# A change to a kernel

A Trainium2 kernel in Tile. Each change is traced through the code before it is run; then its result is given, and at the end why.

## The inputs

From the reference program:

~~~python
kernel_name = 'mk_cond_resid_d2_seqx_r2_6e4bb0'
_drawn_inputs = setup_inputs
def setup_inputs(seed: int=0):
    np.random.seed(seed)
    _w = jnp.asarray
    def _rec_inputs():
        import jax
        import jax.numpy as jnp
        _rk = jax.random.key(seed)
        x = -1.528e-05 + 0.9999 * jax.random.normal(jax.random.fold_in(_rk, 1), (128, 128, 512), jnp.float32)
        _lenS = 128 - jax.random.randint(jax.random.fold_in(_rk, 7), (128,), 0, max(1, 128 // 4) + 1, jnp.int32)
        _lenS2 = 128 - jax.random.randint(jax.random.fold_in(_rk, 8), (128,), 0, max(1, 128 // 4) + 1, jnp.int32)
        cond_1024 = -0.00608245 + 1.00131 * jax.random.normal(jax.random.fold_in(_rk, 11), (128, 512), jnp.float32)
        return (x, cond_1024)
    x, cond_1024 = _rec_inputs()
    def _L0_cond_setup():
        import jax, jax.numpy as jnp
        import numpy as np
        LATENT = 512
        key = jax.random.key(seed)
        k1, k2, k3, k4 = jax.random.split(key, 4)
        B, T, D = (64, 256, LATENT)
        h_t = jax.random.normal(k1, (B, D), dtype=jnp.float32)
        z = jax.random.normal(k2, (B, T, D), dtype=jnp.float32)
        bound = 1.0 / np.sqrt(2 * D)
        W = jax.random.uniform(k3, (D, 2 * D), minval=-bound, maxval=bound, dtype=jnp.float32)
        b = jax.random.uniform(k4, (D,), minval=-bound, maxval=bound, dtype=jnp.float32)
        alpha = jnp.full((D,), 0.1, dtype=jnp.float32)
        return {'h_t': h_t, 'z': z, 'W': W, 'b': b, 'alpha': alpha}
    _L0_cond_all = _L0_cond_setup()
    _L0_cond_in = {k: v for k, v in _L0_cond_all.items() if k in ('W', 'b', 'alpha')}
    del _L0_cond_all
    def _L1_cond_setup():
        import jax, jax.numpy as jnp
        import numpy as np
        N, T, D, H = (64, 256, 512, 512)
        key = jax.random.key(seed)
        k1, k2, k3, k4 = jax.random.split(key, 4)
        x = jax.random.normal(k1, (N, T, D), dtype=jnp.float32)
        h0 = jax.random.normal(k2, (N, H), dtype=jnp.float32)
        Wx = jax.random.normal(k3, (D, H), dtype=jnp.float32) / jnp.sqrt(jnp.float32(D))
        Wh = jax.random.normal(k4, (H, H), dtype=jnp.float32) / jnp.sqrt(jnp.float32(H))
        b = jnp.zeros((H,), dtype=jnp.float32)
        return {'x': x, 'h0': h0, 'Wx': Wx, 'Wh': Wh, 'b': b}
    _L1_cond_all = _L1_cond_setup()
    _L1_cond_in = {k: v for k, v in _L1_cond_all.items() if k in ('Wx', 'Wh', 'b')}
    del _L1_cond_all
    return {'x': x, 'cond_1024': cond_1024, 'L0_cond_W': _L0_cond_in['W'], 'L0_cond_b': _L0_cond_in['b'], 'L0_cond_alpha': _L0_cond_in['alpha'], 'L1_cond_Wx': _L1_cond_in['Wx'], 'L1_cond_Wh': _L1_cond_in['Wh'], 'L1_cond_b': _L1_cond_in['b']}
def setup_inputs(seed=0):
    import zlib
    import numpy as np
    out = dict(_drawn_inputs(seed))
    spreads = {'L0_cond_alpha': (0.10000000149011612, 0.6), 'L1_cond_b': (0.0, 0.1)}
    factors = {'L0_cond_b': 26.719}
    for name, (base, spread) in spreads.items():
        noise = np.random.default_rng([zlib.crc32(name.encode()), seed]).standard_normal(out[name].shape)
        drawn = base * np.exp(spread * noise) if base else spread * noise
        out[name] = jnp.asarray(drawn.astype(out[name].dtype))
    for name, factor in factors.items():
        out[name] = (out[name] * factor).astype(out[name].dtype)
    return out
~~~

## The kernel

This version passes the check below.

~~~python
from contextlib import ExitStack
import concourse.bass as bass
import concourse.tile as tile
from concourse import mybir
from concourse._compat import with_exitstack
F32 = mybir.dt.float32
AF = mybir.ActivationFunctionType
ALU = mybir.AluOpType
@with_exitstack
def kernel_body(
    ctx: ExitStack,
    tc: tile.TileContext,
    x: bass.AP,
    cond: bass.AP,
    w0: bass.AP,
    b0: bass.AP,
    alpha: bass.AP,
    wx1: bass.AP,
    wh1: bass.AP,
    b1: bass.AP,
    out: bass.AP,
):
    nc = tc.nc
    N, T, D = x.shape
    P = 128
    C = D // P
    Q = 4
    S = 32
    G = 4
    H = G // 2
    NG = T // G
    AHEAD = 2 * G
    LAG = 2 * G + 1
    assert N == P and D == Q * C * S and T % G == 0
    const = ctx.enter_context(tc.tile_pool(name="const", bufs=1))
    xpool = ctx.enter_context(tc.tile_pool(name="xpool", bufs=5))
    opool = ctx.enter_context(tc.tile_pool(name="opool", bufs=3))
    tpool = ctx.enter_context(tc.tile_pool(name="tpool", bufs=5))
    spool = ctx.enter_context(tc.tile_pool(name="spool", bufs=1))
    cpool = ctx.enter_context(tc.tile_pool(name="cpool", bufs=1))
    hpool = ctx.enter_context(tc.tile_pool(name="hpool", bufs=2))
    work = ctx.enter_context(tc.tile_pool(name="work", bufs=2))
    psum = ctx.enter_context(tc.tile_pool(name="psum", bufs=1, space=bass.MemoryType.PSUM))
    plan = []
    def at(time, fn, *args):
        plan.append((time, len(plan), fn, args))
    STATE, PRODUCT, DEEP = 3.57, 1.73, 1.56
    OUTER = 1, 5, 6, 3, 7, 2, 4
    def shares(t):
        g, k = divmod(t, G)
        if t < 5:
            return {3: [(0, 1, OUTER[5:6])], 4: [(0, 1, OUTER[6:])]}.get(t, [])
        said = (
            [(1, g - 2, OUTER[4:])], [(0, g + 1, OUTER[:4])],
            [(0, g + 1, OUTER[4:])], [(1, g - 1, OUTER[:4])],
        )[k]
        return [x for x in said if 0 <= x[1] < NG]
    start, clock = [], 24.3
    for t in range(T + LAG + 4):
        start.append(clock)
        layers = (t < T) + (t >= LAG)
        busy = STATE * layers + (STATE + 0.6 if t < G - 1 else 0.0)
        for layer, g, which in shares(t):
            busy += (DEEP if layer == 0 and g > 1 else PRODUCT) * len(which)
        clock += max(busy, STATE + (3.0 if t < T else 0.7))
    x_in = {}
    x_view = x.rearrange("(a i) t (q r) -> t q i a r", i=S, q=Q)
    o_view = out.rearrange("(a i) t (q r) -> t q i a r", i=S, q=Q)
    both = (nc.sync, nc.scalar)
    def load_x(t, engines=(nc.sync,)):
        x_in[t] = xpool.tile([P, C, P], F32, tag="x", name=f"x_{t}")
        for q in range(Q):
            engines[q % len(engines)].dma_start(out=x_in[t][q * S : (q + 1) * S], in_=x_view[t, q])
    def store(t, o):
        for q in range(Q):
            engine = both[q % 2] if t == T - 1 else nc.sync
            engine.dma_start(out=o_view[t, q], in_=o[q * S : (q + 1) * S])
    w_in = {}
    def load_w0(h, name):
        view = w0.rearrange("(a i) (h q r) -> h q i a r", i=S, h=2, q=Q)[h]
        tile_ = tpool.tile([P, C, G, P], F32, tag="T", name=f"{name}_in")
        w_in[name] = tile_.rearrange("p a m r -> p (a m) r")
        for q in range(Q):
            both[q % 2].dma_start(out=w_in[name][q * S : (q + 1) * S], in_=view[q])
    def load_w1(w, name):
        view = w.rearrange("(q c j) n -> q j c n", q=Q, c=C)
        tile_ = tpool.tile([P, C, G, P], F32, tag="T", name=f"{name}_in")
        w_in[name] = tile_.rearrange("p c m r -> p c (m r)")
        for q in range(Q):
            nc.sync.dma_start(out=w_in[name][q * S : (q + 1) * S], in_=view[q])
    rows = const.tile([S, 3, S], F32, tag="rows", name="rows")
    turned = const.tile([S, 3, S], F32, tag="turned", name="turned")
    per_feature = const.tile([P, 3, C], F32, tag="per_feature", name="per_feature")
    leak = const.tile([P, C], F32, tag="leak", name="leak")
    cond_in = work.tile([P, C, P], F32, tag="s", name="cond_in")
    condT = const.tile([P, C, P], F32, tag="condT", name="condT")
    def load_small():
        nc.gpsimd.memset(rows, 0.0)
        for i, v in enumerate((b0, alpha, b1)):
            nc.gpsimd.dma_start(
                out=rows[: Q * C, i], in_=v.rearrange("(a j) -> a j", j=S)
            )
        cond_view = cond.rearrange("(a i) (q r) -> q i a r", i=S, q=Q)
        for q in range(Q):
            nc.gpsimd.dma_start(out=cond_in[q * S : (q + 1) * S], in_=cond_view[q])
    def small_vectors():
        nc.vector.transpose(turned, rows)
        for q in range(Q):
            nc.vector.tensor_copy(
                per_feature[q * S : (q + 1) * S], turned[:, :, q * C : (q + 1) * C]
            )
        nc.vector.tensor_scalar(leak, per_feature[:, 1], -1.0, 1.0, ALU.mult, ALU.add)
    def from_natural(dst, src):
        nc.vector.transpose(
            dst.rearrange("p c (a i) -> p c a i", i=S), src.rearrange("p a (c j) -> p c a j", j=S)
        )
    def to_natural(dst, src):
        nc.vector.transpose(
            dst.rearrange("p a (c j) -> p c a j", j=S), src.rearrange("p c (a i) -> p c a i", i=S)
        )
    def transpose_w0(w_T, name, kc):
        nc.vector.transpose(
            w_T[:, kc].rearrange("p m (q i) -> p m q i", i=S),
            w_in[name].rearrange("p (q m) (c j) -> p c m q j", q=Q, j=S)[:, kc],
        )
    def permute_w1(w_P, name, kc):
        nc.scalar.copy(
            w_P[:, kc].rearrange("p m (q j) -> p m q j", q=Q),
            w_in[name][:, kc].rearrange("p (q m j) -> p m q j", q=Q, m=C),
        )
    PAIRS = {
        "left": {1: (0, 0), 2: (0, 1), 4: (1, 1)}, "right": {1: (0, 0), 2: (1, 0), 3: (1, 1)},
    }
    SUM = {5: 0, 6: 1, 7: 2, 3: 3}
    COMBINATION = {5: 0, 6: 1, 7: 2, 4: 3}
    def sums(eng, out, a, which):
        one, two, op = {
            5: (lambda: a(1, 0), lambda: a(1, 1), ALU.add),
            6: (lambda: out(0), lambda: a(0, 0), ALU.subtract),
            7: (lambda: a(0, 0), lambda: a(1, 0), ALU.subtract),
            3: (lambda: a(0, 1), lambda: out(1), ALU.subtract),
        }[which]
        eng.tensor_tensor(out(SUM[which]), one(), two(), op)
    def combinations(eng, out, b, which):
        one, two = {
            5: (lambda: b(0, 1), lambda: b(0, 0)),
            6: (lambda: b(1, 1), lambda: out(0)),
            7: (lambda: b(1, 1), lambda: b(0, 1)),
            4: (lambda: b(1, 0), lambda: out(1)),
        }[which]
        eng.tensor_tensor(out(COMBINATION[which]), one(), two(), ALU.subtract)
    banks = {}
    def bank(tag, name):
        banks[tag] = psum.tile([P, 4, P], F32, tag=tag, name=f"{tag}_{name}")
    class Layer:
        X, V, V2 = "B0", "B1", "A1"
        def __init__(self, name):
            self.name = name
            self.S, self.kept, self.pre, self.state = {}, {}, {}, {}
            self.w = const.tile([P, C, C, P], F32, tag=f"w{name}", name=f"w{name}")
            self.wh = const.tile([P, C, C, P], F32, tag=f"wh{name}", name=f"wh{name}")
            self.wc = const.tile([P, 4, 2, 2, P], F32, tag=f"wc{name}", name=f"wc{name}")
        def block(self, k, n):
            return self.w[:, 2 * k : 2 * k + 2, 2 * n : 2 * n + 2, :]
        def combine_weights(self, which, eng):
            combinations(eng, lambda j: self.wc[:, j], self.block, which)
        def act(self, g, i, k):
            return ring[g][:, 2 * k : 2 * k + 2, H * i : H * i + H, :]
        def add_up(self, g, which):
            if which == 5:
                self.S[g] = spool.tile(
                    [P, 4, 2, H, P], F32, tag=f"s{self.name}", name=f"s{self.name}_{g}"
                )
            sums(nc.gpsimd, lambda j: self.S[g][:, j], lambda i, k: self.act(g, i, k), which)
        def left(self, g, i):
            return self.S[g][:, SUM[i]] if i in SUM else self.act(g, *PAIRS["left"][i])
        def right(self, i):
            return self.wc[:, COMBINATION[i]] if i in COMBINATION else self.block(*PAIRS["right"][i])
        def multiply(self, g, i, tag, first):
            if first:
                bank(tag, f"{self.name}_{g}_{i}")
            ps = banks[tag].rearrange("p (m h) b -> p m (h b)", m=2)
            a, w = self.left(g, i), self.right(i)
            for m in range(2):
                for c in range(2):
                    nc.tensor.matmul(
                        ps[:, m], w[:, c, m, :], a[:, c],
                        start=first and m == 0 and c == 0, stop=c == 1, skip_group_check=True,
                    )
        def evacuate(self, dst, tag, half):
            for m in range(2):
                f = 2 * half + m
                nc.scalar.activation(
                    dst[:, 2 * m : 2 * m + 2], banks[tag][:, 2 * m : 2 * m + 2], AF.Identity,
                    bias=per_feature[:, 2, f : f + 1],
                )
        def keep(self, g, i, tag, half):
            s = spool.tile([P, 4, P], F32, tag=f"k{self.name}_{i}", name=f"k{self.name}_{g}_{i}")
            self.evacuate(s, tag, half)
            self.kept[i] = s
        def result(self, g, i, half):
            self.pre[g, i, half] = cpool.tile(
                [P, 4, P], F32, tag=f"c{self.name}_{i}{half}", name=f"c{self.name}_{g}_{i}{half}"
            )
            return self.pre[g, i, half]
        def add(self, g, i, half, tag, kept):
            nc.vector.tensor_tensor(self.result(g, i, half), banks[tag], self.kept[kept], ALU.add)
        def last(self, g, tag):
            self.evacuate(self.result(g, 1, 0), tag, 0)
        def products(self, g, which, time):
            X, V, V2 = self.X, self.V, self.V2
            plan_of = {
                1: (X, True, self.keep, (g, "p1", X, 0)),
                5: (V, True, self.keep, (g, "p5", V, 1)),
                6: (X, False, self.keep, (g, "u2", X, 1)),
                3: (V, False, self.add, (g, 0, 1, V, "u2")),
                7: (X, False, self.add, (g, 1, 1, X, "p5")),
                2: (V2, True, self.add, (g, 0, 0, V2, "p1")),
                4: (X, False, self.last, (g, X)),
            }
            for i in which:
                tag, first, fn, args = plan_of[i]
                at(time, self.multiply, g, i, tag, first)
                time += PRODUCT
                at(time + 0.05, fn, *args)
            return time
        def from_inputs(self, t, half):
            g, k = divmod(t, G)
            return self.pre[g, k // H, half][:, k % H :: H]
        def state_bank(self, t, half):
            self.state[t, half] = psum.tile(
                [P, 2, P], F32, tag=f"r{half}{self.name}", name=f"r{half}{self.name}_{t}"
            )
            return self.state[t, half]
        def seed(self, t, half):
            nc.scalar.copy(self.state_bank(t, half), self.from_inputs(t, half))
        def state_product(self, t, half, h):
            alone = (t, half) not in self.state
            ps = self.state_bank(t, half) if alone else self.state[t, half]
            for m in range(2):
                for c in range(C):
                    nc.tensor.matmul(
                        ps[:, m], self.wh[:, c, 2 * half + m, :], h[t - 1][:, c],
                        start=alone and m == 0 and c == 0, stop=c == C - 1, skip_group_check=True,
                    )
    INNER = 1, 2, 6, 3, 7, 4, 5
    class DeepLayer(Layer):
        X, V, V2 = "A0", "B0", "B0"
        def __init__(self, name):
            super().__init__(name)
            self.wi = const.tile([P, 2, 4, 4, P], F32, tag=f"wi{name}", name=f"wi{name}")
            self.inner, self.parts = {}, {}
        def combine_inner(self, kind, which, eng):
            out = self.wi[:, kind]
            if kind == 0:
                w = self.w.rearrange("p (k a) (n b) f -> p a b k n f", a=2, b=2)
                out = out.rearrange("p (k n) j f -> p j k n f", k=2)
                combinations(eng, lambda j: out[:, j], lambda a, b: w[:, a, b], which)
            else:
                combinations(eng, lambda j: out[:, :, j], lambda a, b: self.wc[:, :, a, b], which)
        def add_up_inner(self, g, kind, which, eng):
            if kind == 0 and which == 5:
                self.inner[g] = spool.tile([P, 2, 4, 4, P], F32, tag="inner", name=f"inner_{g}")
            out = self.inner[g][:, kind]
            if kind == 0:
                x = ring[g].rearrange("p (k a) (i b) n -> p b a i k n", a=2, b=2)
                out = out.rearrange("p (i k) j n -> p j i k n", i=2)
                sums(eng, lambda j: out[:, j], lambda b, a: x[:, b, a], which)
            else:
                sums(eng, lambda j: out[:, :, j], lambda b, a: self.S[g][:, :, a, b], which)
        def left_inner(self, g, outer, i):
            if outer in SUM:
                if i in SUM:
                    return self.inner[g][:, 1, SUM[outer], SUM[i]]
                b, a = PAIRS["left"][i]
                return self.S[g][:, SUM[outer], a, b]
            row, col = PAIRS["left"][outer]
            if i in SUM:
                return self.inner[g][:, 0, 2 * row + col, SUM[i]]
            b, a = PAIRS["left"][i]
            return ring[g][:, 2 * col + a, 2 * row + b]
        def right_inner(self, outer, i):
            if outer in COMBINATION:
                o = COMBINATION[outer]
                if i in COMBINATION:
                    return self.wi[:, 1, o, COMBINATION[i]]
                return self.wc[(slice(None), o) + PAIRS["right"][i]]
            k, n = PAIRS["right"][outer]
            if i in COMBINATION:
                return self.wi[:, 0, 2 * k + n, COMBINATION[i]]
            a, b = PAIRS["right"][i]
            return self.w[:, 2 * k + a, 2 * n + b]
        def multiply_deep(self, g, outer, tag, first):
            for n, i in enumerate(INNER):
                part, place = divmod(n, 4)
                if first and place == 0:
                    bank(f"{tag}{part}", f"{self.name}_{g}_{outer}")
                nc.tensor.matmul(
                    banks[f"{tag}{part}"][:, place], self.right_inner(outer, i),
                    self.left_inner(g, outer, i),
                    start=first and place == 0, stop=True, skip_group_check=True,
                )
        def halves(self, tag, other):
            return ((banks[f"{tag}0"], other[:, 0:4]), (banks[f"{tag}1"][:, 0:3], other[:, 4:7]))
        def keep_deep(self, g, i, tag):
            self.kept[i] = spool.tile([P, 7, P], F32, tag=f"k{self.name}_{i}", name=f"k{self.name}_{g}_{i}")
            for ps, s in self.halves(tag, self.kept[i]):
                nc.scalar.copy(s, ps)
        def part(self, g, i, half, fresh):
            if fresh:
                self.parts[g, i] = cpool.tile(
                    [P, 2, 7, P], F32, tag=f"c{self.name}_{i}", name=f"c{self.name}_{g}_{i}"
                )
            return self.parts[g, i][:, half]
        def add_deep(self, g, i, half, tag, kept):
            c = self.part(g, i, half, half == 1)
            k = self.kept[kept]
            for (ps, out), (_, s) in zip(self.halves(tag, c), self.halves(tag, k)):
                nc.vector.tensor_tensor(out, ps, s, ALU.add)
        def last_deep(self, g, tag):
            for ps, out in self.halves(tag, self.part(g, 1, 0, False)):
                nc.scalar.copy(out, ps)
        def products_deep(self, g, which, time):
            plan_of = {
                1: ("A", True, self.keep_deep, (g, "p1", "A")),
                5: ("B", True, self.keep_deep, (g, "p5", "B")),
                6: ("A", False, self.keep_deep, (g, "u2", "A")),
                3: ("B", False, self.add_deep, (g, 0, 1, "B", "u2")),
                7: ("A", False, self.add_deep, (g, 1, 1, "A", "p5")),
                2: ("B", True, self.add_deep, (g, 0, 0, "B", "p1")),
                4: ("A", False, self.last_deep, (g, "A")),
            }
            for i in which:
                tag, first, fn, args = plan_of[i]
                at(time, self.multiply_deep, g, i, tag, first)
                time += DEEP
                at(time + 0.05, fn, *args)
            return time
        def evacuate(self, dst, tag, half):
            nc.scalar.copy(dst, banks[tag])
        def result(self, g, i, half):
            return self.part(g, i, half, half == 1)[:, 0:4]
        def gather(self, t, eng):
            g, k = divmod(t, G)
            c = self.parts[g, k // H]
            if k % H == 0:
                p1_p5 = c[:, :, 0:7:6]
                eng.tensor_tensor(c[:, :, 2:4], c[:, :, 2:4], p1_p5, ALU.add)
            else:
                eng.tensor_tensor(c[:, :, 4], c[:, :, 4], c[:, :, 2], ALU.add)
        def bank_of(self, t):
            self.state[t] = psum.tile([P, 2, 4, P], F32, tag="ra", name=f"ra_{t}")
            return self.state[t][:, :, 0:2]
        def seed_deep(self, t):
            g, k = divmod(t, G)
            c = self.parts[g, k // H]
            out = self.bank_of(t)
            if g == 1:
                nc.scalar.copy(out, c[:, :, k % H : 4 : H])
            elif k % H == 0:
                nc.vector.tensor_tensor(out, c[:, :, 0:3:2], c[:, :, 1:4:2], ALU.add)
            else:
                u3 = c[:, :, 4:5].broadcast_to([P, 2, 2, P])
                nc.vector.tensor_tensor(out, c[:, :, 5:7], u3, ALU.add)
        def state_product(self, t, half, h):
            for m in range(2):
                for c in range(C):
                    nc.tensor.matmul(
                        self.state[t][:, half, m], self.wh[:, c, 2 * half + m, :], h[t - 1][:, c],
                        start=False, stop=c == C - 1, skip_group_check=True,
                    )
        def input_product(self, t):
            g, k = divmod(t, G)
            ps = self.bank_of(t)
            for c in range(C):
                for m in range(C):
                    nc.tensor.matmul(
                        ps[:, m // 2, m % 2], self.w[:, c, m, :], ring[g][:, c, k],
                        start=c == 0 and m % 2 == 0, stop=False, skip_group_check=True,
                    )
    L0, L1 = DeepLayer("a"), Layer("b")
    ring = {}
    h0, h1, s0 = {-1: condT}, {-1: condT}, {}
    two = (slice(0, 2), slice(2, 4))
    def prepare_x(t):
        g, k = divmod(t, G)
        if k == 0:
            ring[g] = tpool.tile([P, C, G, P], F32, tag="T", name=f"T_{g}")
        from_natural(ring[g][:, :, k, :], x_in.pop(t))
    def at_of(t):
        g, k = divmod(t, G)
        return ring[g][:, :, k]
    def gate0(t, i):
        if i == 0:
            s0[t] = work.tile([P, C, P], F32, tag="s", name=f"s_{t}")
            h0[t] = hpool.tile([P, C, P], F32, tag="h0", name=f"h0_{t}")
        for m in range(2):
            f = 2 * i + m
            nc.scalar.activation(
                s0[t][:, f], L0.state[t][:, i, m], AF.Sigmoid, bias=per_feature[:, 0, f : f + 1]
            )
    def mix0(t, i):
        s = s0[t]
        nc.vector.tensor_tensor(s[:, two[i]], s[:, two[i]], at_of(t)[:, two[i]], ALU.mult)
        for m in (2 * i, 2 * i + 1):
            nc.vector.scalar_tensor_tensor(
                s[:, m], h0[t - 1][:, m], leak[:, m : m + 1], s[:, m], ALU.mult, ALU.add
            )
    def tanh0(t, i):
        nc.scalar.activation(h0[t][:, two[i]], s0[t][:, two[i]], AF.Tanh)
    def residual(t, i, h):
        r = at_of(t)[:, two[i]]
        nc.gpsimd.tensor_tensor(r, r, h[t][:, two[i]], ALU.add)
    def tanh1(t, i):
        if i == 0:
            h1[t] = hpool.tile([P, C, P], F32, tag="h1", name=f"h1_{t}")
        ps = L1.state.pop((t, i))
        if t == 0:
            first = work.tile([P, 2, P], F32, tag="first", name=f"first_{i}")
            nc.vector.tensor_tensor(first, ps, L1.from_inputs(t, i), ALU.add)
            ps = first
        nc.scalar.activation(h1[t][:, two[i]], ps, AF.Tanh)
    def finish(t):
        o = opool.tile([P, C, P], F32, tag="o", name=f"o_{t}")
        to_natural(o, at_of(t))
        store(t, o)
    at(0.0, load_small)
    at(0.1, load_w0, 1, "wz")
    at(0.2, load_x, 0, both)
    for n, t in enumerate((4, 5, 6, 7)):
        at(0.3 + 0.01 * n, load_x, t, (both[t % 2],))
    at(0.4, load_w0, 0, "wh0")
    at(0.5, load_x, 1)
    at(12.5, small_vectors)
    at(9.5, prepare_x, 0)
    at(9.51, load_x, 2)
    for kc in range(C):
        at(10.0 + 0.6 * kc, transpose_w0, L0.w, "wz", kc)
    at(11.9, L0.input_product, 0)
    for t, time in ((4, 12.6), (5, 13.3), (6, 14.7), (7, 15.4)):
        at(time, prepare_x, t)
    for i, time in ((5, 14.0), (6, 16.1), (7, 16.8), (4, 17.5)):
        at(time, L0.combine_weights, i, nc.vector)
    for i, time in ((5, 16.2), (6, 17.4), (3, 18.7), (7, 20.0)):
        at(time, L0.add_up, 1, i)
    L0.products(1, OUTER[:1], 14.4)
    L0.products(1, OUTER[1:5], 17.4)
    at(18.2, from_natural, condT, cond_in)
    for kc in range(C):
        at(18.9 + 0.6 * kc, transpose_w0, L0.wh, "wh0", kc)
    at(start[0] + 1.0, prepare_x, 1)
    at(start[0] + 1.01, load_x, 3)
    at(start[0] + 1.02, load_w1, wx1, "wx")
    at(start[0] + 1.03, load_w1, wh1, "wh1")
    at(start[1] + 1.0, prepare_x, 2)
    at(start[2] + 1.0, prepare_x, 3)
    for kc in range(C):
        at(start[3] + 5.0 + 0.5 * kc, permute_w1, L1.w, "wx", kc)
        at(start[4] + 5.0 + 0.5 * kc, permute_w1, L1.wh, "wh1", kc)
    for n, i in enumerate((5, 6, 7, 4)):
        at(start[1] + 1.3 * n, L0.combine_inner, 0, i, nc.gpsimd)
        at(start[2] + 1.3 * n, L0.combine_inner, 1, i, nc.gpsimd)
        at(start[5] + 1.3 * n, L1.combine_weights, i, nc.gpsimd)
    for t in range(T + LAG):
        g, k = divmod(t, G)
        now = start[t]
        if AHEAD <= t + AHEAD < T:
            at(now + 0.01, load_x, t + AHEAD)
        if t < T:
            for i in range(2):
                end = now + STATE * (1 + i) / 2
                at(now + STATE * i / 2, L0.state_product, t, i, h0)
                at(end + 0.05, gate0, t, i)
                at(end + 0.5, mix0, t, i)
                at(end + 1.75, tanh0, t, i)
                at(end + 2.3, residual, t, i, h0)
            if G <= t + 1 < T:
                if t + 1 >= 2 * G:
                    at(now + 1.0, L0.gather, t + 1, nc.vector)
                at(start[G] - 0.9 if t == G - 1 else end + 1.74, L0.seed_deep, t + 1)
            now += STATE
        if t < G - 1:
            at(now + 0.6, L0.input_product, t + 1)
            now += STATE
        u = t - LAG
        if u >= 0:
            for i in range(2):
                end = now + STATE * (1 + i) / 2
                at(now + STATE * i / 2, L1.state_product, u, i, h1)
                at(end + 0.05, tanh1, u, i)
                if u + 1 < T:
                    at(end + 0.5 if (u + 1) % G else now + STATE + 2 * PRODUCT + 0.1, L1.seed, u + 1, i)
                at(end + 0.6, residual, u, i, h1)
            at(end + 1.4, finish, u)
            now += STATE
        for layer, group, which in shares(t):
            if layer == 1:
                now = L1.products(group, which, now)
            elif group == 1:
                now = L0.products(group, which, now)
            else:
                now = L0.products_deep(group, which, now)
        if t < G:
            at((start[2] + 1.1, start[3] + 0.5, start[3] + 1.2, start[3] + 4.5)[t], prepare_x, t + AHEAD)
        elif t + AHEAD < T:
            at(max(start[t] + 2 * STATE + 1.5, 0.3 * start[t] + 0.7 * start[t + 1]), prepare_x, t + AHEAD)
        if k == 0 and t > 0:
            a, b = start[t], start[t + 1]
            at_ = lambda f: a + f * (b - a)
            if g + 1 < NG:
                for i, f in ((5, 0.0), (6, 0.12), (3, 0.4), (7, 0.5)):
                    at(at_(f), L0.add_up, g + 1, i)
                for i, f in ((5, 0.5), (6, 0.56), (3, 0.62), (7, 0.68)):
                    at(at_(f), L0.add_up_inner, g + 1, 0, i, nc.vector)
                for i, time in ((5, at_(0.85)), (6, at_(0.92)), (3, b + 0.01), (7, b + 0.02)):
                    at(time, L0.add_up_inner, g + 1, 1, i, nc.vector)
            if 0 <= g - 1 < NG:
                for n, i in enumerate((5, 6, 3, 7)):
                    one, after = start[t + 1 + n // 2], start[t + 2 + n // 2]
                    at(one + (0.04, 0.55)[n % 2] * (after - one), L1.add_up, g - 1, i)
    with tc.manual_schedule():
        for _, _, fn, args in sorted(plan, key=lambda p: p[:2]):
            fn(*args)
_INS = [
    "x", "cond_1024", "L0_cond_W", "L0_cond_b", "L0_cond_alpha",
    "L1_cond_Wx", "L1_cond_Wh", "L1_cond_b",
]
_OUTS = [((128, 128, 512), "float32")]
def kernel(**inputs):
    import numpy as _np
    import concourse.bacc as _bacc
    import concourse.tile as _tile
    from concourse import mybir as _mybir
    from concourse.bass_utils import run_bass_kernel_spmd as _run
    nc = _bacc.Bacc("TRN2", target_bir_lowering=False, num_devices=1)
    arrays, args = {}, []
    for name in _INS:
        a = _np.ascontiguousarray(inputs[name])
        arrays[f"in_{name}_dram"] = a
        args.append(nc.dram_tensor(f"in_{name}_dram", a.shape, _mybir.dt.from_np(a.dtype), kind="ExternalInput").ap())
    for i, (shape, dtype) in enumerate(_OUTS):
        dt = _mybir.dt.from_np(_np.dtype(dtype))
        args.append(nc.dram_tensor(f"out_{i}_dram", shape, dt, kind="ExternalOutput").ap())
    with _tile.TileContext(nc) as tc:
        kernel_body(tc, *args)
    r = _run(nc, [arrays], core_ids=[0])
    got = tuple(r.results[0][f"out_{i}_dram"] for i in range(len(_OUTS)))
    return got[0]
~~~

## The check

Each version is built for the chip and then run in the instruction-level simulator with its race detector on. The run must end, and the outputs must be finite and agree with the reference within bounds. A version can fail by a data race, a semaphore race, a deadlock, NaN or inf, wrong values, a read of memory that it has not written, or a refusal by the build. The simulator fills memory that was never written with NaN and refuses most reads of bytes that still belong to an earlier tile. Tile gives a tile its slot at its first write; tiles of one tag take their slots in the order in which the code first writes them, while other ready work may be reordered; a deadlock over slots is found when the kernel is built.

## Change 1, to the kernel above

~~~diff
--- before.py
+++ after.py
@@ -340,14 +340,10 @@
             nc.scalar.copy(dst, banks[tag])
         def result(self, g, i, half):
             return self.part(g, i, half, half == 1)[:, 0:4]
-        def gather(self, t, eng):
-            g, k = divmod(t, G)
-            c = self.parts[g, k // H]
-            if k % H == 0:
-                p1_p5 = c[:, :, 0:7:6]
-                eng.tensor_tensor(c[:, :, 2:4], c[:, :, 2:4], p1_p5, ALU.add)
-            else:
-                eng.tensor_tensor(c[:, :, 4], c[:, :, 4], c[:, :, 2], ALU.add)
+        def gather(self, g, i, eng):
+            c = self.parts[g, i]
+            eng.tensor_tensor(c[:, :, 2:4], c[:, :, 2:4], c[:, :, 0:7:6], ALU.add)
+            eng.tensor_tensor(c[:, :, 4], c[:, :, 4], c[:, :, 2], ALU.add)
         def bank_of(self, t):
             self.state[t] = psum.tile([P, 2, 4, P], F32, tag="ra", name=f"ra_{t}")
             return self.state[t][:, :, 0:2]
@@ -475,8 +471,6 @@
                 at(end + 1.75, tanh0, t, i)
                 at(end + 2.3, residual, t, i, h0)
             if G <= t + 1 < T:
-                if t + 1 >= 2 * G:
-                    at(now + 1.0, L0.gather, t + 1, nc.vector)
                 at(start[G] - 0.9 if t == G - 1 else end + 1.74, L0.seed_deep, t + 1)
             now += STATE
         if t < G - 1:
@@ -491,7 +485,7 @@
                 if u + 1 < T:
                     at(end + 0.5 if (u + 1) % G else now + STATE + 2 * PRODUCT + 0.1, L1.seed, u + 1, i)
                 at(end + 0.6, residual, u, i, h1)
-            at(end + 1.4, finish, u)
+            at(start[t + 1] + 0.6 if u + 1 < T else end + 1.4, finish, u)
             now += STATE
         for layer, group, which in shares(t):
             if layer == 1:
@@ -503,16 +497,18 @@
         if t < G:
             at((start[2] + 1.1, start[3] + 0.5, start[3] + 1.2, start[3] + 4.5)[t], prepare_x, t + AHEAD)
         elif t + AHEAD < T:
-            at(max(start[t] + 2 * STATE + 1.5, 0.3 * start[t] + 0.7 * start[t + 1]), prepare_x, t + AHEAD)
+            at(start[t + 1] + 0.7, prepare_x, t + AHEAD)
+        if k == G - 1 and 2 <= g + 1 < NG:
+            for i in range(2):
+                at(start[t] + 0.3 + 5.9 * i, L0.gather, g + 1, i, nc.vector)
         if k == 0 and t > 0:
-            a, b = start[t], start[t + 1]
-            at_ = lambda f: a + f * (b - a)
+            a, b, f = start[t], start[t + 1], 0.5 if t == G else 1.0
             if g + 1 < NG:
-                for i, f in ((5, 0.0), (6, 0.12), (3, 0.4), (7, 0.5)):
-                    at(at_(f), L0.add_up, g + 1, i)
-                for i, f in ((5, 0.5), (6, 0.56), (3, 0.62), (7, 0.68)):
-                    at(at_(f), L0.add_up_inner, g + 1, 0, i, nc.vector)
-                for i, time in ((5, at_(0.85)), (6, at_(0.92)), (3, b + 0.01), (7, b + 0.02)):
+                for i, time in ((5, 0.8), (6, 0.9), (3, 4.8), (7, 8.4)):
+                    at(a + f * time, L0.add_up, g + 1, i)
+                for i, time in ((5, 6.0), (6, 6.7), (3, 7.4), (7, 9.6)):
+                    at(a + f * time, L0.add_up_inner, g + 1, 0, i, nc.vector)
+                for i, time in ((5, a + 11.4 * f), (6, a + 12.0 * f), (3, b + 5.9 * f), (7, b + 6.6 * f)):
                     at(time, L0.add_up_inner, g + 1, 1, i, nc.vector)
             if 0 <= g - 1 < NG:
                 for n, i in enumerate((5, 6, 3, 7)):
~~~

### Trace

Step 1. The hunks in order.
- `gather(self, t, eng)` becomes `gather(self, g, i, eng)`. It does both in-place adds on `parts[g, i]` (cpool tag `ca_i`, one buffer, [P,2,7,P]).
- The old call per step is removed.
- `finish` (ring tile of tag "T", `o`, stores) moves from `end + 1.4` to `start[t + 1] + 0.6`, except for the last u.
- `prepare_x(t + AHEAD)` moves to `start[t + 1] + 0.7` for t >= 4. It touches x tiles (5 slots) and "T" tiles (5 slots).
- `gather` is called in steps with k == 3, for i = 0 and 1.
- `add_up` and `add_up_inner` get new times; they touch `sa` and `inner` (one buffer each). `at_` goes away.

Step 2. Times, because the sorted plan fixes the order that Tile sees. start[0..4] = 24.3, 32.04, 39.78, 47.52, 54.09. start[5] = 60.66, start[6] = 70.47, start[7] = 78.72, start[8] = 89.21, start[9] = 97.97. From t = 9 to t = 124 the lengths are 13.38, 11.82, 14.06 and 12.33 for k = 1, 2, 3, 0.

Step 3. Does `gather` run after its inputs are written? Group g+1 has its deep products in steps 4g+1 and 4g+2. The last one is `last_deep` at `time + 0.05`. For g = 1 that is 70.47 + 3.57 + 3·1.56 + 0.05 = 78.77, and `gather(2, 0)` comes at 79.02. In steady state the sum is start[4g+3] + 0.05 against + 0.3. `gather(g+1, 1)` follows at + 6.2. All 14 blocks of each part are written by then: half 1 by `add_deep` of 3 or 7, half 0 by `add_deep` of 2 or by `last_deep`.

Step 4. Is the arithmetic the same, now that c[4] is updated early? INNER is 1, 2, 6, 3, 7, 4, 5, so 2:4 holds products 6 and 3, and `c[:, :, 0:7:6]` holds 1 and 5. The even seed reads 0, 1, 2, 3, and the odd seed reads 4, 5, 6. Nothing reads c[4] before its update, and the second add sees the updated c[2], as before. The operands are [P,2,2,P] and [P,2,P] in SBUF, legal on VectorE. The dependent pair on one engine needs a semaphore, since the Trainium skill's VectorE page says the DRAIN does not protect a read after a write; Tile emits it from the tracked access to `c`.

Step 5. Do the seeds come after? `seed_deep(4g+4)` is at start[4g+3] + 3.57 + 1.74 = + 5.31, after + 0.3. `seed_deep(4g+6)`, the first user of i = 1, is at start[4g+5] + 5.31. Group 1 has g == 1 in `seed_deep` and is not gathered; `2 <= g + 1 < NG` starts at t = 7 with group 2 and ends at t = 123 with group 31. Each gathered group is gathered once per i, as before.

Step 6. Do the single `ca_i` buffers still turn over? Part (g+1, 1) is first written by product 7 in step 4g+2, in steady state at 7.14 + 1.56 + 0.05 = + 8.75, and `seed_deep(4g+3)` reads the old one at + 5.31. In t = 6 there is no layer 1: product 7 adds at 70.47 + 3.57 + 1.61 = 75.65, while `seed_deep(7)` reads the old part at 75.78. This write waits for a later read. That read is a `nc.scalar.copy` (g == 1), whose bank `ra` hangs on gate0(6); that and its inputs are all traced earlier. Between 75.65 and 75.78 no moved operation falls, so VectorE may pause there without a cycle. The new gathers come at 79.02 or later.

Step 7. Is `finish(u)` still after its residual and before reuse? The residual is at end + 0.6 = start[t] + 7.74 while t < 128, with lengths of 12 or so. In the tail it is start[t] + 4.17, and a step there lasts at least 4.27, so start[t+1] + 0.6 is later. For u = 127 the old form stays: start[136] + 3.57 + 1.4, after `finish(126)` at start[136] + 0.6. The stores follow on the queues as before, with 3 `o` slots.

Step 8. The five "T" slots are the tight place. Order of first writes: wz, wh0, T_0, T_1, wx, wh1, T_2, T_3. T_3 is first written by `prepare_x(12)` at 61.36. T_0, T_1 and T_2 are live; wx was last read by 47.52 + 6.5 and wh1 by `permute_w1` at 54.09 + 6.5 = 60.59. Slots are free in program order. T_4 comes at 98.67 and takes the fifth. T_5 needs T_0: `prepare_x(20)` is in t = 12 at start[13] + 0.7, and `finish(3)`, with u = 3 at t = 12, is at start[13] + 0.6. In general T_{g+5} at start[4g+13] + 0.7 follows `finish(4g+3)` at + 0.6, both on VectorE. Of the other readers of T_g, the layer 1 products end in step 4g+8. The gap of 0.1 is enough, as only order counts.

Step 9. Do x tiles suffice? `load_x(t+8)` is at start[t] + 0.01 and `prepare_x(t+8)` at start[t+1] + 0.7, so two tiles at most are waiting in the steady loop against 5 slots. The last is x_127 at t = 119, prepared at start[120] + 0.7.

Step 10. Is the ring complete when `add_up` reads it? Group g+1 ends with step 4g+7, prepared in t = 4g-1 at start[4g] + 0.7. `add_up(g+1, 5)` is at a + 0.8. For t = 8 this is 89.91 against 90.01. For t = 4, f = 0.5 puts it at 54.49, and x_11 was prepared at 47.52 + 4.5 = 52.02. For g = 30, start[120] + 0.7 against + 0.8. `add_up_inner` kind 0 comes at a + 6.0f or later, and the residual on that group only from step 4g+4.

Step 11. Order within the sums: `add_up` 0.8, 0.9, 4.8, 8.4; kind 0 at 6.0, 6.7, 7.4, 9.6; kind 1 at 11.4, 12.0, then b + 5.9, b + 6.6. Sum 6 needs 5 and sum 3 needs 6; the order 5, 6, 3, 7 holds in each. Kind 1 reads all four blocks of `S`, so it needs 8.4 before 11.4, true for both f. With t = 8 the step is 8.76 long: 9.6 is b + 0.84, 12.0 is b + 3.24, still before b + 5.9.

Step 12. Are the sums ready for the products? In t = 5 the deep products start at b + 3.57, and the last sum is at b + 3.3. From t = 9 they start at b + 7.14, the last sum at b + 6.6. Old readers of `sa` and `inner` end by start[4g-1]; for t = 4 the leftover products 2 and 4 of group 1 read `act`, not `S`, since neither is in `SUM`. So the one buffer is free at 54.49.

Step 13. Names: `at_` has no remaining use, `f` is a number in that block, and the layer 1 loop uses `one, after`. `start[t + 1]` is within T + LAG + 4 entries.

Step 14. Every moved access keeps its writer before its reader in program order, and no new slot inversion appeared. The riskiest is `prepare_x` at `start[t + 1] + 0.7` into the slot of a ring tile, closed by `finish` at `start[t + 1] + 0.6`. Expected: the version passes.

Verdict before the run: it passes the check (chance of passing: 93 in 100).

### Result

The version passed the check. It also gave the right result on a Trainium2 chip.

## Why change 1 passed

A near version read memory that it had not written, or went out of bounds:

~~~text
RuntimeError: Attempt to read data for sbuf tensor inner_2_523 (id: 56) accessed memory that's uninitialized
~~~

From that version to this one:

~~~diff
--- before.py
+++ after.py
@@ -501,13 +501,13 @@
         if k == G - 1 and 2 <= g + 1 < NG:
             for i in range(2):
-                at(start[t] + 6.2 + i, L0.gather, g + 1, i, nc.vector)
+                at(start[t] + 0.3 + 5.9 * i, L0.gather, g + 1, i, nc.vector)
         if k == 0 and t > 0:
-            a, b = start[t], start[t + 1]
+            a, b, f = start[t], start[t + 1], 0.5 if t == G else 1.0
             if g + 1 < NG:
                 for i, time in ((5, 0.8), (6, 0.9), (3, 4.8), (7, 8.4)):
-                    at(a + time, L0.add_up, g + 1, i)
+                    at(a + f * time, L0.add_up, g + 1, i)
                 for i, time in ((5, 6.0), (6, 6.7), (3, 7.4), (7, 9.6)):
-                    at(a + time, L0.add_up_inner, g + 1, 0, i, nc.vector)
-                for i, time in ((5, a + 11.4), (6, a + 12.0), (3, b + 5.9), (7, b + 6.6)):
+                    at(a + f * time, L0.add_up_inner, g + 1, 0, i, nc.vector)
+                for i, time in ((5, a + 11.4 * f), (6, a + 12.0 * f), (3, b + 5.9 * f), (7, b + 6.6 * f)):
                     at(time, L0.add_up_inner, g + 1, 1, i, nc.vector)
             if 0 <= g - 1 < NG:
~~~

It could most easily break at t = 4, where group 2's sums share a short step with no layer 1. Step 5 starts at 60.66 and its deep products at 64.23: outer 1 then, outer 5 at 65.79. Outer 5 reads kind 1 of `inner` through `self.inner[g][:, 1, SUM[outer], SUM[i]]`. The line `f = 0.5 if t == G else 1.0` puts the last kind 1 sums at b + 2.95 = 63.61 and b + 3.3 = 63.96, before either product.

In the near version, without `f`, kind 1 sums 5, 6, 3 and 7 came at 65.49, 66.09, 66.56 and 67.26. At 65.79 only sum 5 had been written, so the read of `inner_2` met unwritten bytes, as the message says. The pair is likely outer 5 with inner product 6, the first in `INNER` to read a missing block. From t = 9 the products start 7.14 into the step, after b + 6.6, so full spacing is enough there.

The rule comes from the message and the code: a read traced ahead of its write has no writer to wait for.

The near version's gather for i = 0, at `start[t] + 6.2 + i`, also followed `seed_deep` at + 5.31, which would have seeded ungathered sums; that effect was not run.

The trace in hindsight. The forecast was right. Step 12 decided it: "deep products start at b + 3.57, and the last sum is at b + 3.3" is the order of sums before products that the near version lost, there against outer 5 at b + 5.13. Step 5 covers the second place where the two versions differ, gather at + 0.3 against the seed at + 5.31. Step 14 ranked `prepare_x` after `finish` as riskiest; its order holds, and the near run failed at the `inner` sums instead. The pass settles the doubts over the one-buffer tags in steps 6 and 12 and the "T" slots in step 8. Step 7 has one false number: its lengths "of 12 or so" do not hold at t = 125 and t = 126, where `shares` returns nothing and a step lasts 7.14. There `finish(u)` at `start[t + 1] + 0.6` falls, up to rounding, at the same start[t] + 7.74 as the second residual. On an exact tie the sort keeps the residual first, because it entered `plan` first, and the pass agrees with that order. The conclusion of step 7 holds, but with no margin in those two steps.

To carry over. When a change retimes producers in a hand-written plan by fixed offsets, recompute the shorter warm-up steps separately and compare each producer's time with its first consumer's, since an offset that fits the steady step can trace the read first.
